# A change to a kernel

A Trainium2 kernel in raw Bass. Each change is traced through the code before it is run; then its result is given, and at the end why.

## The inputs

From the reference program:

~~~python
kernel_name = 'mk_perceiver_d1_seqx_r4_c18f9a'
~~~

The reference program's inputs, by name, type and shape:

~~~text
x: float32 [32, 64, 256]
ctx_1024: float32 [32, 1601, 256]
L0_xattn_W_Q: float32 [256, 256]
L0_xattn_b_Q: float32 [256]
L0_xattn_W_K: float32 [256, 256]
L0_xattn_b_K: float32 [256]
L0_xattn_W_V: float32 [256, 256]
L0_xattn_b_V: float32 [256]
L0_xattn_W_O: float32 [256, 256]
L0_xattn_b_O: float32 [256]
L0_attn_Win: float32 [256, 1024]
L0_attn_bin: float32 [1024]
L0_attn_Wx: float32 [512, 48]
L0_attn_bx: float32 [48]
L0_attn_Wdt: float32 [16, 512]
L0_attn_bdt: float32 [512]
L0_attn_A_log: float32 [512, 16]
L0_attn_Dp: float32 [512]
L0_attn_Wout: float32 [512, 256]
L0_attn_bout: float32 [256]
L0_ffn_router_w: float32 [8, 256]
L0_ffn_router_b: float32 [8]
L0_ffn_w1: float32 [8, 1024, 256]
L0_ffn_b1: float32 [8, 1024]
L0_ffn_w2: float32 [8, 256, 1024]
L0_ffn_b2: float32 [8, 256]
~~~

## The kernel

This version passes the check below. Parts that the changes do not touch are left out, as marked.

~~~python
import concourse.bass as bass
from concourse import mybir
from contextlib import ExitStack
F32 = mybir.dt.float32
F32R = mybir.dt.float32r
ACT = mybir.ActivationFunctionType
ALU = mybir.AluOpType
AX = mybir.AxisListType.X
P = 128
BATCH, LATENTS, DIM = 32, 64, 256
KEYS = 1601
TOK = BATCH * LATENTS
TT = TOK // P
KD = DIM // P
HEADS, HD = 16, 16
HPM = P // HD
# ... lines 17 to 26 stand in the diff
KI = INNER // P
EXPERTS, FF = 8, 1024
KF = FF // P
CHUNKS = [(0, 512), (512, 512), (1024, 512), (1536, KEYS - 1536)]
TILES = [(s, min(P, KEYS - s)) for s in range(0, KEYS, P)]
NT = len(TILES)
KEYS_EVEN = KEYS + KEYS % 2
VW = HD + 1
class Names:
    pass
def even(n):
    return n + n % 2
def column_tiles(v):
    return v.rearrange("(m p) -> p m", p=P)
def normalize_and_transpose(nc, tag, x_tok, xn, xn_T, ident, clear=None, load=None):
    with ExitStack() as ctx:
# ... lines 43 to 45 left out
        banks = [ctx.enter_context(nc.psum_tensor(f"{tag}_T{i}", [P, BANK], F32)) for i in range(8)]
# ... lines 47 to 53 left out
        GROUPS = 4
        GT = TT // GROUPS
# ... lines 56 to 64 left out
        def _(dve):
            def statistics(g):
# ... lines 67 to 72 left out
                nc.vector.tensor_scalar(rstd[:, g * GT:(g + 1) * GT], mean_var[:, g * GT:(g + 1) * GT, 1], EPS, None,
                                        ALU.add).then_inc(var_ready, 1)
            def normalize(g):
# ... lines 76 to 79 left out
                for t in range(g * GT, (g + 1) * GT):
                    nc.vector.tensor_scalar(xn[:, t, :], x_tok[:, t, :], mean_var[:, t, 0:1], rstd[:, t:t + 1],
                                            ALU.subtract, ALU.mult).then_inc(normed, 1)
            for g in range(GROUPS):
# ... lines 84 to 86 left out
            normalize(GROUPS - 1)
        @block.tensor
        def _(pe):
            for g in range(GROUPS):
# ... lines 91 to 97 left out
        def _(act):
# ... lines 99 to 101 left out
            def copy(g):
                for k in range(KD):
                    act.wait_ge(transposed, g * KD + k + 1)
                    nc.scalar.copy(xn_T[:, k, g * BANK:(g + 1) * BANK], banks[g * KD + k][:, :])
            for g in range(GROUPS):
# ... lines 107 to 109 left out
            copy(GROUPS - 2)
            copy(GROUPS - 1)
# ... lines 112 to 126 left out
def project_queries(nc, d, s, xn_T):
    with ExitStack() as ctx:
# ... lines 129 to 133 left out
        banks = [ctx.enter_context(nc.psum_tensor(f"q_bank{i}", [P, BANK], F32)) for i in range(4)]
# ... lines 135 to 138 left out
        copied = ctx.enter_context(nc.semaphore("q_copied"))
        block = ctx.enter_context(nc.Block())
        @block.sync
        def _(sp):
# ... lines 143 to 145 left out
            sp.dma_start(s.bk[:, :], column_tiles(d.b_K), allow_slow_non_contiguous=True).then_inc(loaded, 16)
        @block.gpsimd
        def _(pool):
# ... lines 149 to 158 left out
            nc.gpsimd.tensor_tensor(s.head_mask[:, :], tile_mask[:, 0:HPG], tile_mask[:, HPG:HPM], ALU.add) \
                .then_inc(mask_made, 1)
        @block.vector
        def _(dve):
            dve.wait_ge(loaded, 80)
            nc.vector.tensor_copy(s.wk_hi[:, :, :], wk[:, :, :]).then_inc(hi_made, 1)
            nc.vector.tensor_copy(s.wv_hi[:, :, :], wv[:, :, :]).then_inc(hi_made, 1)
            dve.wait_ge(hi_made, 2)
            for lo, whole, hi in ((s.wk_lo, wk, s.wk_hi), (s.wv_lo, wv, s.wv_hi)):
                nc.vector.tensor_tensor(lo[:, :, :], whole[:, :, :], hi[:, :, :].bitcast(F32), ALU.subtract) \
                    .then_inc(hi_made, 1)
            for v in s.values:
                nc.vector.memset(v[:, :, :, HD:VW], 1.0)
            n = 0
# ... lines 173 to 179 stand in the diff
                                              s.queries[natural, g, c * BANK:(c + 1) * BANK])
        @block.tensor
        def _(pe):
            pe.wait_ge(loaded, 80)
            n = 0
            for m in range(KD):
                for c in range(TOK // BANK):
                    if n >= 4:
                        pe.wait_ge(copied, 2 * (n - 3))
                    for k in range(KD):
                        last = nc.tensor.matmul(banks[n % 4][:, :], wq[:, k, m * P:(m + 1) * P],
                                                xn_T[:, k, c * BANK:(c + 1) * BANK],
                                                start=(k == 0), stop=(k == KD - 1))
                    last.then_inc(projected, 1)
                    n += 1
        @block.scalar
        def _(act):
            n = 0
            for m in range(KD):
# ... lines 199 to 205 stand in the diff
UNITS = []
waiting = []
for c in range(len(CHUNKS)):
    for unit in [("k", m, c) for m in range(KD)] + [("v", j) for j in (2 * c, 2 * c + 1) if 2 * j < NT]:
        UNITS += [unit] + waiting[:2]
        waiting = waiting[2:]
    UNITS += waiting
    waiting = [("max", pair, c) for pair in range(HEADS // 2)]
UNITS += waiting
UNITS += [("row", m) for m in range(KD)]
WORK_BANKS = 3
NU = len(UNITS)
UNITS += [None] * (-NU % WORK_BANKS)
PLACES = 4
SPREAD = NU - KD
BESIDE = [[[u for u in range(SPREAD) if u * PLACES * (NT - 1) // SPREAD == t * PLACES + i] for i in range(PLACES)]
          for t in range(NT)]
# ... lines 223 to 228 stand in the diff
    with ExitStack() as ctx:
        def sb(name, shape, dt=F32):
            return ctx.enter_context(nc.sbuf_tensor(name, shape, dt))
        def sem(name):
            return ctx.enter_context(nc.semaphore(name))
# ... lines 234 to 239 stand in the diff
        max_part = [sb(f"max_part{i}", [P, HEADS // 2, len(CHUNKS)]) for i in range(2)]
        neg_max = [sb(f"neg_max{i}", [P, HEADS // 2]) for i in range(2)]
        max_all = [sb(f"max_all{i}", [P, KD, BANK]) for i in range(2)]
        probs = [sb(f"probs{i}", [P, HEADS * LATENTS]) for i in range(2)]
        mixed = [sb(f"mixed{i}", [P, 4 * LATENTS]) for i in range(2)]
        work = [ctx.enter_context(nc.psum_tensor(f"work{i}", [P, BANK], F32)) for i in range(WORK_BANKS)]
        scores = [ctx.enter_context(nc.psum_tensor(f"scores{i}", [P, KD * BANK], F32)) for i in range(2)]
        acc = ctx.enter_context(nc.psum_tensor("acc", [P, BANK], F32))
        ctx_loaded = [sem(f"ctx_loaded{i}") for i in range(2)]
# ... lines 249 to 257 stand in the diff
        scores_ready = sem("scores_ready")
        scores_shifted = sem("scores_shifted")
        exp_done = sem("exp_done")
        probs_used = sem("probs_used")
        acc_copied = sem("acc_copied")
        mixed_stored = [sem(f"mixed_stored{i}") for i in range(2)]
        block = ctx.enter_context(nc.Block())
        NC = len(CHUNKS)
# ... lines 266 to 274 stand in the diff
                for c, (start, size) in enumerate(CHUNKS):
                    g = b * NC + c
                    if not isinstance(b, int) or g >= 2:
                        sp.wait_ge(lo_split, g - 1)
                    sp.dma_start(s.ctx_whole[c % 2][:, :, 0:size],
                                 d.ctx_T[bass.ds(b, 1), :, start:start + size]
                                 .rearrange("a (k p) s -> p (a k) s", p=P)).then_inc(ctx_loaded[c % 2], 16)
            load(0)
            with sp.Fori(1, batches) as b:
                load(b)
        @block.gpsimd
        def _(pool):
            def mask_queries(b, par, tokens):
                if not isinstance(b, int) or b >= 1:
                    pool.wait_ge(probs_used, (b - 1) * NT + CREDIT)
                    pool.wait_ge(q_split, b)
                for half in range(2):
                    two = slice(2 * half, 2 * half + 2)
                    shape = [P, 2, HPG, LATENTS]
                    q = tokens[:, two, :].rearrange("p g (a l) -> p g a l", a=1).to_broadcast(shape)
                    mask = s.head_mask[:, :].rearrange("p (b h a) -> p b h a", b=1, a=1).to_broadcast(shape)
                    nc.gpsimd.tensor_tensor(q_whole[:, two, :].rearrange("p g (h l) -> p g h l", h=HPG), q, mask,
                                            ALU.mult).then_inc(q_masked, 1)
                    nc.gpsimd.tensor_tensor(q_hi[par][:, two, :].rearrange("p g (h l) -> p g h l", h=HPG), q, mask,
                                            ALU.mult).then_inc(q_masked, 1)
                pool.wait_ge(q_masked, (b + 1) * 4)
                nc.gpsimd.tensor_tensor(q_lo[par][:, :, :], q_whole[:, :, :], q_hi[par][:, :, :].bitcast(F32),
                                        ALU.subtract).then_inc(q_split, 1)
            def split(b, c):
                n = even(CHUNKS[c][1])
# ... lines 305 to 317 stand in the diff
            if pairs:
                with pool.Fori(0, pairs) as i:
                    prepare(i * 2 + 1, 1)
                    prepare(i * 2 + 2, 0)
            prepare(batches - 1, 1, more=False)
        @block.vector
        def _(dve):
            def split(b, c):
                g = b * NC + c
                n = even(CHUNKS[c][1])
                dve.wait_ge(ctx_loaded[c % 2], (b * (NC // 2) + c // 2 + 1) * 16)
                if not isinstance(b, int) or g >= 2:
                    before = LAST_OF_CHUNK[c - 2] + (NU if c >= 2 else 0)
                    dve.wait_ge(unit_done, (b - 1) * NU + before + 1)
                nc.vector.tensor_copy(ctx_hi[c % 2][:, :, 0:n], s.ctx_whole[c % 2][:, :, 0:n]) \
# ... lines 333 to 352 stand in the diff
                        .then_inc(unit_evacuated, 1)
                    if u == SPREAD - 1:
                        wait_evacuated(dve, b, u)
                        nc.vector.tensor_reduce(neg_max[par][:, :], max_part[par][:, :, :], AX, ALU.max, negate=True) \
                            .then_inc(maxima_done, 1)
                else:
                    nc.vector.tensor_copy(max_all[par][:, UNITS[u][1], :], bank[:, :]).then_inc(unit_evacuated, 1)
            def prepare(b, par, units, more):
                for u in units:
                    if UNITS[u][0] != "v":
                        unit(b, par, u)
                    if u in LAST_OF_CHUNK:
                        c = LAST_OF_CHUNK.index(u) + 2
                        if c < NC:
                            split(b, c)
                        elif more:
                            split(b + 1, c - NC)
            def shift(b, par, t):
                n = b * NT + t
                rows = TILES[t][1]
                bank = scores[(par * NT + t) % 2][0:rows, :]
                dve.wait_ge(scores_ready, n + 1)
                nc.vector.tensor_tensor(bank, bank, max_all[par][0:rows, :, :].rearrange("p m n -> p (m n)"),
                                        ALU.add).then_inc(scores_shifted, 1)
            def attend(b, par, ahead, more=True):
                wait_evacuated(dve, b, NU - 1)
                shift(b, par, 0)
                for t in range(NT):
                    for place in range(PLACES):
                        if place == 1 and t + 1 < NT:
                            shift(b, par, t + 1)
                        if ahead:
                            prepare(b + 1, 1 - par, BESIDE[t][place], more)
            nc.vector.memset(acc[:, :], 0.0)
            split(0, 0)
            split(0, 1)
            prepare(0, 0, range(NU), True)
# ... lines 390 to 392 left out
                    attend(i * 2 + 1, 1, True)
            attend(batches - 2, 0, True, more=False)
            attend(batches - 1, 1, False)
        @block.scalar
        def _(act):
            def unit(b, par, u):
                if UNITS[u][0] == "k":
                    _, m, c = UNITS[u]
# ... lines 401 to 410 stand in the diff
                    rows = TILES[2 * j][1]
                    act.wait_ge(unit_done, b * NU + u + 1)
# ... lines 413 to 419 stand in the diff
                    slot = (par * NT + t) % 2
                    rows = TILES[t][1]
                    act.wait_ge(scores_shifted, n + 1)
                    act.wait_ge(probs_used, n + 1)
                    nc.scalar.activation(probs[slot][0:rows, :], scores[slot][0:rows, :], ACT.Exp,
                                         scale=1.0 / HD ** 0.5).then_inc(exp_done, 1)
                    if ahead:
                        for units in BESIDE[t]:
# ... lines 428 to 433 left out
                act.dma_start(d.mixed[bass.ds(b, 1), :, :].rearrange("a p n -> p a n"),
# ... lines 435 to 439 left out
            for u in range(NU):
# ... lines 441 to 450 left out
        def _(pe):
            def unit(b, par, u):
                if UNITS[u] is None:
                    return
                kind = UNITS[u][0]
                bank = work[u % WORK_BANKS]
                if not isinstance(b, int) or b * NU + u - WORK_BANKS >= 0:
                    if u >= WORK_BANKS:
                        wait_evacuated(pe, b, u - WORK_BANKS)
                    else:
                        wait_evacuated(pe, b - 1, min(u + len(UNITS) - WORK_BANKS, NU - 1))
                if kind == "k":
                    _, m, c = UNITS[u]
                    n = even(CHUNKS[c][1])
                    if m == 0:
                        pe.wait_ge(lo_split, b * NC + c + 1)
                    cols = slice(m * P, (m + 1) * P)
                    parts = [(w, x, k) for w, x in ((s.wk_hi, ctx_hi), (s.wk_hi, ctx_lo), (s.wk_lo, ctx_hi))
                             for k in range(KD)]
                    for i, (w, x, k) in enumerate(parts):
                        last = nc.tensor.matmul(bank[:, 0:n], w[:, k, cols], x[c % 2][:, k, 0:n],
                                                start=(i == 0), stop=(i == len(parts) - 1))
                elif kind == "v":
                    j = UNITS[u][1]
                    c = j // 2
                    for i, t in enumerate(range(2 * j, min(2 * j + 2, NT))):
                        start, rows = TILES[t]
                        at = start - CHUNKS[c][0]
                        parts = [(x, w, k) for k in range(KD)
                                 for x, w in ((ctx_hi, s.wv_hi), (ctx_hi, s.wv_lo), (ctx_lo, s.wv_hi))]
                        for n, (x, w, k) in enumerate(parts):
                            last = nc.tensor.matmul(bank[0:rows, i * DIM:(i + 1) * DIM],
                                                    x[c % 2][:, k, at:at + rows], w[:, k, :],
                                                    start=(n == 0), stop=(n == len(parts) - 1))
                elif kind == "max":
                    _, pair, c = UNITS[u]
# ... lines 487 to 493 stand in the diff
                else:
                    m = UNITS[u][1]
                    pe.wait_ge(maxima_done, b + 1)
                    for j in range(4):
                        last = nc.tensor.matmul(bank[:, j * P:(j + 1) * P],
                                                neg_max[par][:, 4 * m + j:4 * m + j + 1].to_broadcast([P, P]),
                                                s.ident[:, :], start=True, stop=True)
                last.then_inc(unit_done, 1)
            def score(b, par, t, m):
                start, rows = TILES[t]
                bank = scores[(par * NT + t) % 2]
# ... lines 505 to 511 stand in the diff
                                                keys[par][:, g, start:start + rows], q[par][:, g, :],
                                                start=(q is q_hi), stop=(q is q_lo))
                if m == KD - 1:
                    last.then_inc(scores_ready, 1)
            def mix(b, par, t, half):
                rows = TILES[t][1]
                if half == 0:
                    pe.wait_ge(exp_done, b * NT + t + 1 + CREDIT)
                if half == 0 and t == 0:
                    pe.wait_ge(acc_copied, b + 1)
                    wait_evacuated(pe, b, max(u for u in range(NU) if UNITS[u][0] == "v"))
                p = probs[(par * NT + t) % 2]
                for g in range(2 * half, 2 * half + 2):
                    for j in range(4):
                        h = 4 * g + j
                        last = nc.tensor.matmul(
                            acc[32 * j:32 * j + VW, par * DIM + g * LATENTS:par * DIM + (g + 1) * LATENTS],
                            s.values[par][0:rows, t, h, :], p[0:rows, h * LATENTS:(h + 1) * LATENTS],
# ... lines 530 to 532 left out
            def attend(b, par, ahead):
                for t in range(NT):
                    for place in range(PLACES):
                        if place < 2:
                            if t + 1 < NT:
                                score(b, par, t + 1, place)
                            elif ahead:
# ... lines 540 to 546 left out
            for u in range(NU):
# ... lines 548 to 556 left out
def attention_memory(nc, ctx):
    def sb(name, shape, dt=F32):
        return ctx.enter_context(nc.sbuf_tensor(name, shape, dt))
    s = Names()
    s.queries, s.head_mask, s.bk = sb("queries", [P, GROUPS, TOK]), sb("head_mask", [P, HPG]), sb("bk", [P, KD])
    s.wk_hi, s.wk_lo = sb("wk_hi", [P, KD, DIM], F32R), sb("wk_lo", [P, KD, DIM], F32R)
    s.wv_hi, s.wv_lo = sb("wv_hi", [P, KD, DIM], F32R), sb("wv_lo", [P, KD, DIM], F32R)
    s.ctx_whole = [sb(f"ctx_whole{i}", [P, KD, BANK]) for i in range(2)]
    s.values = [sb(f"values{i}", [P, NT, HEADS, VW]) for i in range(2)]
    return s
def attention_output(nc, d, s):
    with ExitStack() as ctx:
        def sb(name, shape, dt=F32):
            return ctx.enter_context(nc.sbuf_tensor(name, shape, dt))
        def sem(name):
            return ctx.enter_context(nc.semaphore(name))
        G = HEADS // 4
        PAIR = P // LATENTS
        CB = BANK // LATENTS
        CT = BANK // P
        mixed = sb("mixed_b", [P, BATCH, G, LATENTS])
        mixed_T = sb("mixed_T", [P, G, TOK])
        row_of = sb("row_of", [P, P, 32])
        inverse = sb("inverse", [P, G * LATENTS])
# ... lines 581 to 583 left out
        spread = [ctx.enter_context(nc.psum_tensor(f"o_spread{i}", [P, PAIR, G * LATENTS], F32)) for i in range(4)]
        outs = [ctx.enter_context(nc.psum_tensor(f"o_outs{i}", [P, BANK], F32)) for i in range(4)]
        loaded, cleared, sums_loaded = sem("o_loaded"), sem("o_cleared"), sem("o_sums_loaded")
        mixed_loaded = [sem(f"mixed_loaded{c}") for c in range(TOK // BANK)]
# ... lines 588 to 592 left out
        NCH = TOK // BANK
        @block.sync
        def _(sp):
            sp.dma_start(inverse[:, :], d.mixed.rearrange("b (j i) n -> b j i n", i=32)[:, :, HD, :]
                         .rearrange("b j n -> (b j) n")).then_inc(sums_loaded, 16)
            for c in range(NCH):
                batches = slice(c * CB, (c + 1) * CB)
# ... lines 600 to 602 left out
        def _(act):
            act.dma_start(bo[:, :], d.b_O.rearrange("(a n) -> a n", a=1).to_broadcast([P, DIM])).then_inc(loaded, 16)
            act.wait_ge(cleared, 2)
            for j in range(4):
                rows = slice(32 * j, 32 * j + HD)
# ... lines 608 to 612 left out
            for c in range(NCH):
                act.wait_ge(divided, CT * (c + 1))
                for g in range(G):
                    part = mixed_T[:, g, c * BANK:(c + 1) * BANK]
                    nc.scalar.activation(part, part, ACT.Identity, bias=bv[:, g:g + 1]).then_inc(biased, 1)
        @block.gpsimd
        def _(pool):
# ... lines 620 to 627 left out
            nc.gpsimd.tensor_tensor(s.x_tok[:, :, :], s.x_tok[:, :, :],
                                    bo[:, :].rearrange("p (a n) -> p a n", a=1).to_broadcast([P, TT, DIM]), ALU.add) \
# ... lines 630 to 659 left out
        def _(dve):
            def divide(c):
                dve.wait_ge(mixed_loaded[c], 16)
                for t in range(CT * c, CT * (c + 1)):
                    dve.wait_ge(spread_done, t + 1)
                    nc.vector.tensor_tensor(
                        mixed_T[:, :, t * P:(t + 1) * P].rearrange("p g (b l) -> p b g l", l=LATENTS),
                        mixed[:, PAIR * t:PAIR * (t + 1), :, :],
                        spread[t % 4][:, :, :].rearrange("p b (g l) -> p b g l", l=LATENTS), ALU.mult) \
                        .then_inc(divided, 1)
            def add(c):
                for t in range(CT * c, CT * (c + 1)):
                    dve.wait_ge(projected, t + 1)
                    nc.vector.tensor_tensor(s.x_tok[:, t, :], s.x_tok[:, t, :], outs[t % 4][:, 0:DIM], ALU.add) \
# ... lines 674 to 678 left out
            for c in range(NCH):
                if c + 1 < NCH:
                    divide(c + 1)
                add(c)
HALF = 1024
BC_COLS = 96
NCH = TOK // BANK
def ssm_weights(nc, ctx, s):
    def sb(name, shape):
        return ctx.enter_context(nc.sbuf_tensor(name, shape, F32))
# ... lines 689 to 711 left out
def ssm_projections(nc, d, s, xn_T):
    with ExitStack() as ctx:
        def sb(name, shape, dt=F32):
            return ctx.enter_context(nc.sbuf_tensor(name, shape, dt))
        def sem(name):
            return ctx.enter_context(nc.semaphore(name))
# ... lines 718 to 721 left out
        z = [sb(f"z{i}", [P, BANK]) for i in range(2)]
        log = [sb(f"log{i}", [P, BANK]) for i in range(RING)]
        lost = [sb(f"lost{i}", [P, BANK]) for i in range(RING)]
        banks = [ctx.enter_context(nc.psum_tensor(f"s_bank{i}", [P, BANK], F32)) for i in range(BANKS)]
# ... lines 726 to 733 left out
        def piece(n):
            m, c = divmod(n, NCH)
            return m, slice(c * BANK, (c + 1) * BANK)
# ... lines 737 to 749 left out
        def _(pool):
            def lose(n):
                m, cols = piece(n)
                pool.wait_ge(rounded, n + 1)
                nc.gpsimd.tensor_tensor(lost[n % RING][:, :], s.delta[:, m, cols], lost[n % RING][:, :],
                                        ALU.subtract).then_inc(lost_ready, 1)
# ... lines 756 to 764 left out
        def _(pe):
            def bank(n):
# ... lines 767 to 769 left out
                elif former >= DT:
                    pe.wait_ge(dt_raw, former - DT + 1)
                elif former >= XP:
                    pe.wait_ge(xp_done, former - XP + 1)
                elif former >= 0:
                    pe.wait_ge(xs_done, former + 1)
                return banks[n % BANKS]
            def from_tokens(n, m, cols):
                out = bank(n)
# ... lines 779 to 784 left out
            for c in range(NCH):
                cols = slice(c * BANK, (c + 1) * BANK)
                out = bank(XP + c)
# ... lines 788 to 792 left out
            for n in range(PIECES):
                m, cols = piece(n)
                out = bank(DT + n)
# ... lines 796 to 802 left out
        def _(act):
            for n in range(PIECES):
                m, cols = piece(n)
                act.wait_ge(filled, n + 1)
                nc.scalar.activation(s.xs[:, m, cols], banks[n % BANKS][:, :], ACT.Silu, bias=s.bin[:, m:m + 1]) \
                    .then_inc(xs_done, 1)
            for c in range(NCH):
                act.wait_ge(filled, XP + c + 1)
                nc.scalar.activation(xp[:, c * BANK:(c + 1) * BANK], banks[(XP + c) % BANKS][0:BC_COLS, :],
                                     ACT.Identity, bias=s.bx[:, 0:1]).then_inc(xp_done, 1)
            nc.scalar.activation(s.a[:, :, :], s.a[:, :, :], ACT.Exp)
            def raw(n):
                m, cols = piece(n)
                act.wait_ge(filled, DT + n + 1)
                nc.scalar.activation(s.dtx[:, m, cols], banks[(DT + n) % BANKS][:, :], ACT.Identity,
                                     bias=s.bdt[:, m:m + 1]).then_inc(dt_raw, 1)
# ... lines 819 to 826 left out
            for n in range(PIECES):
# ... lines 828 to 831 left out
                nc.scalar.activation(log[n % RING][:, :], s.delta[:, m, cols], ACT.Ln, bias=1.0).then_inc(dt_log, 1)
            for n in range(PIECES):
# ... lines 834 to 837 left out
                nc.scalar.activation(z[n % 2][:, :], banks[(Z + n) % BANKS][:, :], ACT.Silu,
                                     bias=s.bin[:, KI + m:KI + m + 1]).then_inc(z_done, 1)
        @block.vector
        def _(dve):
            def round_off(n):
                m, cols = piece(n)
                dve.wait_ge(dt_exp, n + 1)
                nc.vector.tensor_scalar(lost[n % RING][:, :], s.delta[:, m, cols], 1.0, -1.0, ALU.add, ALU.add) \
# ... lines 846 to 854 left out
            for n in range(PIECES):
# ... lines 856 to 858 left out
                nc.vector.scalar_tensor_tensor(l, v, 0.0, l, ALU.max, ALU.add).then_inc(clamped, 1)
# ... lines 860 to 864 left out
                nc.vector.tensor_tensor(delta, l, lost[n % RING][:, :], ALU.add).then_inc(dt_done, 1)
def ssm_scan(nc, d, s):
    with ExitStack() as ctx:
        def sb(name, shape, dt=F32):
            return ctx.enter_context(nc.sbuf_tensor(name, shape, dt))
        def sem(name):
            return ctx.enter_context(nc.semaphore(name))
# ... lines 872 to 888 left out
        def each_state(engine, half, body):
# ... lines 890 to 892 left out
            with engine.Fori(0, (STATE - 4) // 2) as i:
# ... lines 894 to 898 left out
        def _(sp):
# ... lines 900 to 902 left out
            for half in range(HALVES):
                cols = slice(half * HALF, (half + 1) * HALF)
                def load(n, par, r):
                    at_least(sp, hc_done, r - KI)
                    for i, dst in enumerate((b_all, c_all)):
                        sp.dma_start(dst[par][:, :], d.bc[i, bass.ds(n, 1), cols].to_broadcast([P, HALF])) \
# ... lines 909 to 917 left out
        def _(act):
            act.wait_ge(a_signed, 1)
            act.wait_ge(da_cut, KI)
            for half in range(HALVES):
                def decay(n, par, r):
                    for k in range(KI):
                        at_least(act, h_done, r + k + 1 - KI)
                        nc.scalar.activation(by_batch(da[k][:, :])[:, :, 1:],
                                             by_batch(s.delta[:, k, half * HALF:(half + 1) * HALF])[:, :, 1:],
                                             ACT.Exp, scale=s.a[:, k, bass.ds(n, 1)]).then_inc(da_done, 1)
# ... lines 928 to 941 left out
        def _(dve):
            def scan(r, k):
# ... lines 944 to 946 left out
                nc.vector.tensor_tensor_scan(h[k][:, :], da[k][:, :], dbx[k][:, :], 0.0,
                                             ALU.mult, ALU.add).then_inc(h_done, 1)
# ... lines 949 to 957 left out
            for half in range(HALVES):
                def states(n, par, r):
                    for k in range(KI):
# ... lines 961 to 963 left out
                        elif not isinstance(n, int) or n > 0:
# ... lines 965 to 967 left out
                for k in range(KI):
                    out = half * KI + k
                    cols = slice(half * HALF, (half + 1) * HALF)
                    yk = s.y[:, k, cols]
                    dve.wait_ge(summed, (half + 1) * STEPS - KI + k + 1)
                    nc.vector.scalar_tensor_tensor(yk, s.xs[:, k, cols], s.dp[:, k:k + 1], y[k][:, :],
                                                   ALU.mult, ALU.add).then_inc(y_added, 1)
# ... lines 975 to 978 left out
        def _(pe):
            for half in range(HALVES):
                def add_up(n, par, r):
                    for k in range(KI):
                        pe.wait_ge(hc_done, r + k + 1)
                        if half > 0 and isinstance(n, int) and n == 0:
                            pe.wait_ge(y_added, (half - 1) * KI + k + 1)
                        for c in range(HALF // BANK):
                            cols = slice(c * BANK, (c + 1) * BANK)
                            last = nc.tensor.matmul(y[k][:, cols], s.ident[:, :], hc[k % 2][:, cols],
                                                    start=(isinstance(n, int) and n == 0),
                                                    stop=(isinstance(n, int) and n == STATE - 1))
                        last.then_inc(summed, 1)
                each_state(pe, half, add_up)
def by_batch(a):
    return a.rearrange("p (b l) -> p b l", l=LATENTS)
def loads(half, n, par):
    return (n - par) * 16 + 32 + half * STATE * 16
def at_least(engine, semaphore, value):
    if not isinstance(value, int) or value > 0:
        engine.wait_ge(semaphore, value)
def ssm_output(nc, s):
    with ExitStack() as ctx:
        banks = [ctx.enter_context(nc.psum_tensor(f"out_bank{i}", [P, BANK], F32)) for i in range(4)]
# ... lines 1003 to 1007 left out
        def _(pool):
            for t in range(TT):
                nc.gpsimd.tensor_tensor(s.x_tok[:, t, :], s.x_tok[:, t, :], s.bout[:, :], ALU.add) \
# ... lines 1011 to 1021 left out
        def _(dve):
            for t in range(TT):
                dve.wait_ge(bias_added, t + 1)
                dve.wait_ge(projected, t + 1)
                nc.vector.tensor_tensor(s.x_tok[:, t, :], s.x_tok[:, t, :], banks[t % 4][:, 0:DIM], ALU.add) \
# ... lines 1027 to 1032 left out
def route(nc, d, s, xn, xn_T):
    with ExitStack() as ctx:
        def sb(name, shape, dt=F32):
            return ctx.enter_context(nc.sbuf_tensor(name, shape, dt))
        def sem(name):
            return ctx.enter_context(nc.semaphore(name))
        E = EXPERTS
# ... lines 1040 to 1042 left out
        earlier = sb("earlier", [P, P])
# ... lines 1044 to 1050 left out
        before = sb("before", [P, TT, E, E])
        same = sb("same", [P, TT, E, E])
# ... lines 1053 to 1066 left out
        bank = ctx.enter_context(nc.psum_tensor("r_bank", [P, TT * E], F32))
# ... lines 1068 to 1091 left out
        def _(pool):
# ... lines 1093 to 1107 left out
            for t in range(TT):
                for i in range(2):
                    nc.gpsimd.indirect_dma_start(d.rows, bass.IndirectOffsetOnAxis(s.row[:, i, t:t + 1], 0),
# ... lines 1111 to 1113 left out
        def _(pe):
            pe.wait_ge(loaded, 32)
            for t in range(TT):
                for k in range(KD):
                    last = nc.tensor.matmul(bank[:, t * E:(t + 1) * E], xn_T[:, k, t * P:(t + 1) * P], rw[:, k, :],
# ... lines 1119 to 1130 left out
        def _(dve):
# ... lines 1132 to 1148 left out
            then(nc.vector.tensor_tensor(L, bank[:, :].rearrange("p (t e) -> p t e", e=E), across(rb[:, :], te), ALU.add))
            then(nc.vector.tensor_reduce(top[:, :], L, AX, ALU.max))
            nc.vector.tensor_tensor(coef[:, :, :], L, over(top[:, :], te), ALU.subtract).then_inc(shifted, 1)
            nc.vector.tensor_tensor(before[:, :, :, :], across(L, tee), over(L, tee), ALU.is_gt)
# ... lines 1153 to 1155 left out
            then(nc.vector.tensor_tensor(before[:, :, :, :], before[:, :, :, :], same[:, :, :, :], ALU.add))
            then(nc.vector.tensor_reduce(place[:, :, :], before[:, :, :, :], AX, ALU.add))
# ... lines 1158 to 1161 left out
            then(nc.vector.tensor_reduce(total[:, :], coef[:, :, :], AX, ALU.add))
# ... lines 1163 to 1166 left out
            for t in range(TT):
                then(nc.vector.tensor_tensor(counts[:, t + 1, :], counts[:, t, :], total_bank[:, t * E:(t + 1) * E],
                                             ALU.add))
# ... lines 1170 to 1172 left out
            then(nc.vector.tensor_reduce(n_blocks[:, :], filled[:, :, :], AX, ALU.add))
            then(nc.vector.tensor_tensor(starts[:, :, :], lower[:, :, :], across(n_blocks[:, :], [P, E, E]), ALU.mult))
            then(nc.vector.tensor_reduce(start[:, :], starts[:, :, :], AX, ALU.add))
            then(nc.vector.tensor_tensor(ends[:, :], start[:, :], n_blocks[:, :], ALU.add))
            be = [P, BLOCKS, E]
            then(nc.vector.tensor_tensor(passed[:, :, :], over(block_index[:, :], be), across(ends[:, :], be), ALU.is_ge))
            then(nc.vector.tensor_reduce(block_f[:, :], passed[:, :, :], AX, ALU.add))
            nc.vector.tensor_scalar(s.block_expert[:, :], block_f[:, :], float(E - 1), None, ALU.min)
            then(nc.vector.tensor_scalar(start[:, :], start[:, :], float(SLOTS), None, ALU.mult))
            then(nc.vector.tensor_tensor(place[:, :, :], counts[:, 0:TT, :], across(start[:, :], te), ALU.add))
            then(nc.vector.tensor_tensor(place[:, :, :], place[:, :, :],
                                         prefix_bank[:, :].rearrange("p (t e) -> p t e", e=E), ALU.add))
            FAR = float(BLOCKS * SLOTS)
            for i, (away, pick) in enumerate(((FAR, ALU.min), (-FAR, ALU.max))):
                then(nc.vector.tensor_scalar(masked[:, :, :], chosen[:, :, :], -away, away, ALU.mult, ALU.add))
                then(nc.vector.tensor_tensor(masked[:, :, :], masked[:, :, :], place[:, :, :], ALU.add))
# ... lines 1189 to 1192 left out
                then(nc.vector.tensor_reduce(s.weight[:, i, :], hit[:, :, :], AX, ALU.add))
def experts(nc, d, s):
    with ExitStack() as ctx:
        def sb(name, shape, dt=F32):
            return ctx.enter_context(nc.sbuf_tensor(name, shape, dt))
        def sem(name):
            return ctx.enter_context(nc.semaphore(name))
# ... lines 1200 to 1217 left out
        up = [ctx.enter_context(nc.psum_tensor(f"up{i}", [P, BANK], F32)) for i in range(QUARTERS)]
        turned = ctx.enter_context(nc.psum_tensor("turned", [P, BANK], F32))
        down = [ctx.enter_context(nc.psum_tensor(f"down{i}", [P, BANK], F32)) for i in range(ST)]
# ... lines 1221 to 1231 left out
        def each_block(engine, body):
# ... lines 1233 to 1235 left out
            with engine.Fori(0, pairs) as i:
# ... lines 1237 to 1241 left out
        def _(sp):
            def load(j, par, more):
                e = sp.value_load(s.block_expert[0:1, bass.ds(j, 1)], min_val=0, max_val=EXPERTS - 1)
                at_least(sp, w1_split, j - 1)
                at_least(sp, w2_split, j - 1)
                sp.dma_start(w1[par][:, :, :], d.w1_T[bass.ds(e, 1), :, :].rearrange("a (k p) f -> p (a k) f", p=P)) \
                    .then_inc(w_loaded[par], 16)
                sp.dma_start(w2[par][:, :, :], d.w2_T[bass.ds(e, 1), :, :].rearrange("a (k p) n -> p (a k) n", p=P)) \
                    .then_inc(w_loaded[par], 16)
                at_least(sp, rows_turned, j - 1)
                sp.dma_start(rows[par][:, :, :], d.rows[bass.ds(j * SLOTS, SLOTS), :]
# ... lines 1253 to 1258 left out
        def _(pool):
            def split(j, par, more):
                pool.wait_ge(w1_hi_done, j + 1)
                nc.gpsimd.tensor_tensor(w1_lo[par][:, :, :], w1[par][:, :, :], w1_hi[par][:, :, :].bitcast(F32),
                                        ALU.subtract).then_inc(w1_split, 1)
            each_block(pool, split)
        @block.vector
        def _(dve):
            def prepare(j, par, part):
# ... lines 1268 to 1271 left out
                elif part == 1:
                    nc.vector.tensor_copy(w2_hi[par][:, :, :], w2[par][:, :, :]).then_inc(w2_hi_done, 1)
                    e = dve.value_load(s.block_expert[0:1, bass.ds(j, 1)], min_val=0, max_val=EXPERTS - 1)
                    nc.vector.tensor_copy(b1[par][:, :], b1_all[:, bass.ds(e, 1), :].rearrange("p a k -> p (a k)")) \
                        .then_inc(b1_chosen, 1)
                elif part == 2:
                    dve.wait_ge(w2_hi_done, j + 1)
                    nc.vector.tensor_tensor(w2_lo[par][:, :, :], w2[par][:, :, :], w2_hi[par][:, :, :].bitcast(F32),
                                            ALU.subtract).then_inc(w2_split, 1)
                else:
                    dve.wait_ge(x_hi_done, j + 1)
                    nc.vector.tensor_tensor(x_lo[par][:, :, :], turned[:, :].rearrange("p (k n) -> p k n", k=KD),
                                            x_hi[par][:, :, :].bitcast(F32), ALU.subtract).then_inc(x_split, 1)
            def compute(j, par, more):
                for q in range(QUARTERS):
                    dve.wait_ge(gelu_done, (j * QUARTERS + q + 1) * FQ)
                    part = slice(q * FQ, (q + 1) * FQ)
                    nc.vector.tensor_copy(h_hi[:, part, :], hidden[:, part, :]).then_inc(h_hi_done, 1)
                    dve.wait_ge(h_hi_done, j * QUARTERS + q + 1)
                    nc.vector.tensor_tensor(h_lo[:, part, :], hidden[:, part, :], h_hi[:, part, :].bitcast(F32),
                                            ALU.subtract).then_inc(h_split, 1)
                    if more:
                        prepare(j + 1, 1 - par, q)
                e = dve.value_load(s.block_expert[0:1, bass.ds(j, 1)], min_val=0, max_val=EXPERTS - 1)
                at_least(dve, y_stored[par], (j - par) * 8)
                for t in range(ST):
                    dve.wait_ge(down_done, j * ST + t + 1)
                    nc.vector.tensor_tensor(y[par][:, t:t + 1, :], down[t][:, 0:DIM].rearrange("p (a n) -> p a n", a=1),
                                            b2_all[:, bass.ds(e, 1), :], ALU.add).then_inc(y_done, 1)
# ... lines 1301 to 1305 left out
        def _(act):
# ... lines 1307 to 1309 left out
            def store(j, par):
                act.wait_ge(y_done, (j + 1) * ST)
                act.dma_start(d.results[bass.ds(j * SLOTS, SLOTS), :].rearrange("(t p) n -> p t n", p=P), y[par][:, :, :]) \
                    .then_inc(y_stored[par], 16)
            def compute(j, par, more):
                act.wait_ge(b1_chosen, j + 1)
                for f in range(KF):
# ... lines 1317 to 1319 left out
                    nc.scalar.activation(hidden[:, f, :], up[q][:, i * SLOTS:(i + 1) * SLOTS], ACT.Gelu,
                                         bias=b1[par][:, f:f + 1]).then_inc(gelu_done, 1)
                if more:
                    rows_hi(j + 1, 1 - par)
                if not isinstance(j, int) or j > 0:
# ... lines 1325 to 1331 left out
        def _(pe):
# ... lines 1333 to 1340 left out
            def compute(j, par, more):
                pe.wait_ge(w1_split, j + 1)
                pe.wait_ge(x_split, j + 1)
                for f in range(KF):
# ... lines 1345 to 1347 left out
                    cols = slice(f * P, (f + 1) * P)
# ... lines 1349 to 1355 left out
                if more:
# ... lines 1357 to 1371 left out
def combine(nc, d, s):
    with ExitStack() as ctx:
# ... lines 1374 to 1380 left out
        def _(pool):
            for n in range(2 * TT):
                t, i = divmod(n, 2)
                at_least(pool, added, n - RING + 1)
                nc.gpsimd.indirect_dma_start(fetched[n % RING][:, :], None, d.results,
                                             bass.IndirectOffsetOnAxis(s.row[:, i, t:t + 1], 0)) \
                    .then_inc(fetched_sem[n % RING], 16)
        @block.vector
        def _(dve):
            for n in range(2 * TT):
# ... lines 1391 to 1393 left out
                nc.vector.scalar_tensor_tensor(s.x_tok[:, t, :], fetched[n % RING][:, :], s.weight[:, i, t:t + 1],
                                               s.x_tok[:, t, :], ALU.mult, ALU.add).then_inc(added, 1)
# ... lines 1396 to 1420 left out
            def sb(name, shape):
                return inner.enter_context(nc.sbuf_tensor(name, shape, F32))
# ... lines 1423 to 1463 left out
def build(nc, shapes):
    def array(name):
        return nc.dram_tensor(f"in_{name}", shapes[name], F32, kind="ExternalInput").ap()
# ... lines 1467 to 1478 left out
    d.rows = nc.dram_tensor("scratch_rows", (BLOCKS * SLOTS, DIM), F32).ap()
    d.results = nc.dram_tensor("scratch_results", (BLOCKS * SLOTS, DIM), F32).ap()
    d.out = nc.dram_tensor("out", (TOK, DIM), F32, kind="ExternalOutput").ap()
    perceiver(nc, d)
def kernel(**inputs):
# ... lines 1484 to 1489 left out
    return r.results[0]["out"].reshape(BATCH, LATENTS, DIM)
~~~

## The check

Each version is built for the chip and then run in the instruction-level simulator with its race detector on. The run must end, and the outputs must be finite and agree with the reference within bounds. A version can fail by a data race, a semaphore race, a deadlock, NaN or inf, wrong values, a read of memory that it has not written, or a refusal by the build. The simulator fills memory that was never written with NaN and refuses most reads of bytes that still belong to an earlier tile.

## Change 1, to the kernel above

~~~diff
--- before.py
+++ after.py
@@ -17,10 +17,10 @@
 GROUPS, HPG = HEADS // 4, 4
 SIDE = HPG * HD
 GCOLS = HPG * LATENTS
-def sides(g):
-    natural = slice((g % 2) * SIDE, (g % 2 + 1) * SIDE)
-    other = slice((1 - g % 2) * SIDE, (2 - g % 2) * SIDE)
-    return natural, other
+def lo_side(g):
+    return slice((g % 2) * SIDE, (g % 2 + 1) * SIDE)
+def hi_side(g):
+    return lo_side(g + 1)
 BANK = 512
 EPS = 1e-5
 INNER, STATE, RANK = 512, 16, 16
@@ -173,7 +173,7 @@
             for m in range(KD):
                 for c in range(TOK // BANK):
                     for g in (2 * m, 2 * m + 1):
-                        natural, other = sides(g)
+                        natural, other = lo_side(g), hi_side(g)
                         n += 1
                         dve.wait_ge(copied, n)
                         nc.vector.tensor_copy(s.queries[other, g, c * BANK:(c + 1) * BANK],
@@ -199,7 +199,7 @@
                 for c in range(TOK // BANK):
                     act.wait_ge(projected, n + 1)
                     for g in (2 * m, 2 * m + 1):
-                        natural, other = sides(g)
+                        natural, other = lo_side(g), hi_side(g)
                         nc.scalar.activation(s.queries[natural, g, c * BANK:(c + 1) * BANK], banks[n % 4][natural, :],
                                              ACT.Identity, bias=bq[natural, m:m + 1]).then_inc(copied, 1)
                     n += 1
@@ -223,6 +223,8 @@
 BESIDE[-1][-1] = list(range(SPREAD, NU))
 LAST_OF_CHUNK = [max(u for u in range(NU) if UNITS[u][0] == "v" and UNITS[u][1] // 2 == c)
                  for c in range(len(CHUNKS))]
+K_UNITS = [u for u in range(NU) if UNITS[u][0] == "k"]
+KRING = 2
 CREDIT = 2
 STORE_CREDIT = 16
 def attention(nc, d, s, batches=BATCH):
@@ -234,6 +236,8 @@
         ctx_hi = [sb(f"ctx_hi{i}", [P, KD, BANK], F32R) for i in range(2)]
         ctx_lo = [sb(f"ctx_lo{i}", [P, KD, BANK], F32R) for i in range(2)]
         keys = [sb(f"keys{i}", [P, GROUPS, KEYS_EVEN], F32R) for i in range(2)]
+        k_whole = [sb(f"k_whole{i}", [P, BANK]) for i in range(KRING)]
+        k_hi = [sb(f"k_hi{i}", [P, BANK], F32R) for i in range(KRING)]
         q_whole = sb("q_whole", [P, GROUPS, GCOLS])
         q_hi = [sb(f"q_hi{i}", [P, GROUPS, GCOLS], F32R) for i in range(2)]
         q_lo = [sb(f"q_lo{i}", [P, GROUPS, GCOLS], F32R) for i in range(2)]
@@ -249,9 +253,10 @@
         hi_split = sem("hi_split")
         lo_split = sem("lo_split")
         unit_done = sem("unit_done")
-        key_hi_done = sem("key_hi_done")
+        keys_hi = sem("keys_hi")
+        keys_lo = sem("keys_lo")
         unit_evacuated = sem("unit_evacuated")
-        values_copied = sem("values_copied")
+        unit_copied = sem("unit_copied")
         maxima_done = sem("maxima_done")
         q_masked = sem("q_masked")
         q_split = sem("q_split")
@@ -266,9 +271,12 @@
         n_v = sum(u is not None and u[0] == "v" for u in UNITS)
         pairs = (batches - 1) // 2
         def wait_evacuated(engine, b, u):
-            of_engine = [i for i in range(NU) if (UNITS[i][0] == "v") == (UNITS[u][0] == "v")]
-            engine.wait_ge(values_copied if UNITS[u][0] == "v" else unit_evacuated,
-                           b * len(of_engine) + of_engine.index(u) + 1)
+            copied = UNITS[u][0] in ("k", "v")
+            of_engine = [i for i in range(NU) if (UNITS[i][0] in ("k", "v")) == copied]
+            engine.wait_ge(unit_copied if copied else unit_evacuated, b * len(of_engine) + of_engine.index(u) + 1)
+        def wait_keys(engine, b, u):
+            engine.wait_ge(keys_hi, b * len(K_UNITS) + K_UNITS.index(u) + 1)
+            engine.wait_ge(keys_lo, (b * len(K_UNITS) + K_UNITS.index(u) + 1) * 2)
         @block.sync
         def _(sp):
             def load(b):
@@ -305,13 +313,34 @@
                 pool.wait_ge(hi_split, b * NC + c + 1)
                 nc.gpsimd.tensor_tensor(ctx_lo[c % 2][:, :, 0:n], s.ctx_whole[c % 2][:, :, 0:n],
                                         ctx_hi[c % 2][:, :, 0:n].bitcast(F32), ALU.subtract).then_inc(lo_split, 1)
+            def split_keys(b, par, u, before):
+                _, m, c = UNITS[u]
+                start, n = CHUNKS[c][0], even(CHUNKS[c][1])
+                i = K_UNITS.index(u)
+                wait_evacuated(pool, b, u)
+                for g in (2 * m, 2 * m + 1):
+                    side = lo_side(g)
+                    pool.wait_ge(*before)
+                    nc.gpsimd.tensor_tensor(keys[par][side, g, start:start + n], k_whole[i % KRING][side, 0:n],
+                                            k_hi[i % KRING][side, 0:n].bitcast(F32), ALU.subtract) \
+                        .then_inc(keys_lo, 1)
+                    before = (keys_lo, (b * len(K_UNITS) + i) * 2 + g % 2 + 1)
+                return before
             def prepare(b, par, more=True):
-                mask_queries(b, par, s.queries[:, :, bass.ds(b * LATENTS, LATENTS)])
-                for c in range(2, NC):
-                    split(b, c)
-                if more:
-                    for c in range(2):
-                        split(b + 1, c)
+                before = (lo_split, b * NC + 2)
+                for u in range(NU):
+                    if UNITS[u][0] == "k":
+                        before = split_keys(b, par, u, before)
+                    if u == K_UNITS[KD - 1]:
+                        pool.wait_ge(*before)
+                        mask_queries(b, par, s.queries[:, :, bass.ds(b * LATENTS, LATENTS)])
+                        before = (q_split, b + 1)
+                    if u in LAST_OF_CHUNK:
+                        c = LAST_OF_CHUNK.index(u) + 2
+                        if c < NC or more:
+                            pool.wait_ge(*before)
+                            split(b + c // NC, c % NC)
+                            before = (lo_split, (b + c // NC) * NC + c % NC + 1)
             split(0, 0)
             split(0, 1)
             prepare(0, 0)
@@ -333,20 +362,20 @@
                     .then_inc(hi_split, 1)
             def unit(b, par, u):
                 kind = UNITS[u][0]
-                dve.wait_ge(unit_done, b * NU + u + 1)
+                if kind == "k":
+                    wait_evacuated(dve, b, u)
+                else:
+                    dve.wait_ge(unit_done, b * NU + u + 1)
                 bank = work[u % WORK_BANKS]
                 if kind == "k":
                     _, m, c = UNITS[u]
                     start, size = CHUNKS[c]
                     n = even(size)
+                    i = K_UNITS.index(u)
                     for g in (2 * m, 2 * m + 1):
-                        natural, other = sides(g)
-                        dve.wait_ge(key_hi_done, b * GROUPS * NC + c * GROUPS + g + 1)
-                        low = nc.vector.scalar_tensor_tensor(
-                            keys[par][other, g, start:start + n], bank[natural, 0:n], s.bk[natural, m:m + 1],
-                            keys[par][natural, g, start:start + n].bitcast(F32), ALU.add, ALU.subtract)
-                        if g % 2 == 1:
-                            low.then_inc(unit_evacuated, 1)
+                        high = nc.vector.tensor_copy(keys[par][hi_side(g), g, start:start + n],
+                                                     k_hi[i % KRING][lo_side(g), 0:n].bitcast(F32))
+                    high.then_inc(keys_hi, 1)
                 elif kind == "max":
                     _, pair, c = UNITS[u]
                     nc.vector.reduce_max(max_part[par][:, pair, c:c + 1], bank[:, 0:CHUNKS[c][1]], AX) \
@@ -401,10 +430,14 @@
                     start, size = CHUNKS[c]
                     n = even(size)
                     act.wait_ge(unit_done, b * NU + u + 1)
-                    for g in (2 * m, 2 * m + 1):
-                        natural, other = sides(g)
-                        nc.scalar.activation(keys[par][natural, g, start:start + n], work[u % WORK_BANKS][natural, 0:n],
-                                             ACT.Identity, bias=s.bk[natural, m:m + 1]).then_inc(key_hi_done, 1)
+                    i = K_UNITS.index(u)
+                    if not isinstance(b, int) or b > 0 or i >= KRING:
+                        act.wait_ge(keys_hi, b * len(K_UNITS) + i + 1 - KRING)
+                        act.wait_ge(keys_lo, (b * len(K_UNITS) + i + 1 - KRING) * 2)
+                    nc.scalar.activation(k_hi[i % KRING][:, 0:n], work[u % WORK_BANKS][:, 0:n],
+                                         ACT.Identity, bias=s.bk[:, m:m + 1])
+                    nc.scalar.activation(k_whole[i % KRING][:, 0:n], work[u % WORK_BANKS][:, 0:n],
+                                         ACT.Identity, bias=s.bk[:, m:m + 1]).then_inc(unit_copied, 1)
                 elif UNITS[u][0] == "v":
                     j = UNITS[u][1]
                     tiles = min(2, NT - 2 * j)
@@ -413,7 +446,7 @@
                     nc.scalar.copy(
                         s.values[par][0:rows, 2 * j:2 * j + tiles, :, 0:HD],
                         work[u % WORK_BANKS][0:rows, 0:tiles * DIM].rearrange("p (t h e) -> p t h e", t=tiles, h=HEADS)) \
-                        .then_inc(values_copied, 1)
+                        .then_inc(unit_copied, 1)
             def attend(b, par, ahead):
                 for t in range(NT):
                     n = b * NT + t
@@ -487,7 +520,7 @@
                     start, size = CHUNKS[c]
                     if pair == 0:
                         pe.wait_ge(q_split, b + 1)
-                        wait_evacuated(pe, b, UNITS.index(("k", KD - 1, c)))
+                        wait_keys(pe, b, UNITS.index(("k", KD - 1, c)))
                     g, at = pair // 2, (pair % 2) * P
                     last = nc.tensor.matmul(bank[:, 0:even(size)], q_hi[par][:, g, at:at + P],
                                             keys[par][:, g, start:start + even(size)], start=True, stop=True)
@@ -505,7 +538,7 @@
                 if m == 0:
                     pe.wait_ge(exp_done, b * NT + t + 1)
                     if t == 0:
-                        wait_evacuated(pe, b, UNITS.index(("k", KD - 1, NC - 1)))
+                        wait_keys(pe, b, UNITS.index(("k", KD - 1, NC - 1)))
                 for g in (2 * m, 2 * m + 1):
                     for q in (q_hi, q_lo):
                         last = nc.tensor.matmul(bank[0:rows, g * GCOLS:(g + 1) * GCOLS],
~~~

### Trace

1. Hunks in order.
- `sides` becomes `lo_side` and `hi_side`.
- Both query-projection loops unpack the new names.
- `K_UNITS` and `KRING = 2` are added.
- SBUF gains `k_whole` (F32) and `k_hi` (F32R), two each of [128, 512].
- Semaphores `key_hi_done` and `values_copied` go; `keys_hi`, `keys_lo` and `unit_copied` come.
- `wait_evacuated` is regrouped into k/v against max/row; `wait_keys` is new.
- Pool gains `split_keys`, and its `prepare` is reordered with a `before` chain.
- The DVE k unit becomes two copies; ACT's k unit becomes two full-height activations.
- ACT's v unit increments `unit_copied`.
- PE's max and score waits become `wait_keys`.

2. Sides. For g=0, `lo_side` is 0:64 and `hi_side(0)=lo_side(1)` is 64:128. For g=1 they are 64:128 and 0:64. These are the old natural and other, so the query hunks change nothing. In keys the halves swap roles: high parts now sit on the far side, low parts on the near side. Does the dot product survive? `s.queries` holds the same values on both sides, and `head_mask` adds mask columns 0:4 and 4:8, so rows h and h+4 are treated alike. The contraction over 128 partitions still gives q·(hi+lo).

3. Unit numbering. Chunk 0 gives units 0,1 (k) and 2,3 (v). Chunk 1 has k at 4,7 and v at 10,13; chunk 2 has k at 16,19 and v at 22,25; chunk 3 has k at 28,31 and v at 34. Max units end at 46, rows are 47 and 48, so NU=49 and the list is padded to 51. `K_UNITS`=[0,1,4,7,16,19,28,31] and `LAST_OF_CHUNK`=[3,13,25,34]. There are 8 k and 7 v, so `unit_copied` rises 15 per batch; `unit_evacuated` rises 34.

4. Do the increments match? ACT adds one per k (on the second activation) and one per v. DVE adds to `unit_evacuated` only for max and row, since the k branch adds `keys_hi` instead. The last max, u=46, waits inside its own group. ACT's loop at lines 428–433 is left out; its `unit` body handles both kinds, as it did before.

5. Work-bank release. PE unit 3 waits for unit 0: `unit_copied >= 1`, after both ACT reads. DVE no longer reads that bank for k, so ACT alone frees it. Unit 0 of the next batch waits min(48,48), unit 1 waits min(49,48), unit 2 waits min(50,48). All mean row 48, whose DVE predecessors 46 and 47 are in the same queue. Only the second activation signals; the Trainium skill page on PSUM calls the ScalarE queue strict FIFO, so the earlier activation is ahead of it. Nothing on ACT reads those outputs.

6. The ring. i=2 (u=4) waits `keys_hi >= 1` and `keys_lo >= 2`: unit 0 has been consumed by DVE and by both Pool ops. i=7 waits 6 and 12. In batch b, i=0 waits 8b-1 and 16b-2, covering i=6 of the former batch, which used slot 0. Correct. DVE's first copy has no increment; the second carries it, on a strict FIFO queue.

7. Pool's chain; the GPSIMD page warns that cores run on past one another. Batch 0: `before=(lo_split,2)`, met by split(0,0) and split(0,1). u=0: `keys_lo` waits become 1 after g=0, then 2. u=1: 3, then 4. Then the mask, `before=(q_split,1)`; u=3 waits it and splits chunk 2, giving `lo_split` 3. u=13 gives 4; u=25 has c=4, so split(1,0) and 5; u=34 split(1,1) and 6. Batch 1 starts by waiting 1*4+2=6. Matches. For the last batch c=4,5 are skipped and `before` stays unchanged. Each increment is ordered behind the last, so no `keys_lo` wait is met by a mixture.

8. Could the reordering deadlock? The mask for b now follows k units 0 and 1 of b. Those need `lo_split` for chunk 0, made in the former `prepare`, then ACT's copies. `BESIDE` puts u at place u: tile t holds 4t to 4t+3. PE unit 5 (tile 1) waits `q_split` and keys 0,1. ACT copies those after exp of tile 0; DVE copies them at tile 0 places 0 and 1, the second after shift(1), which needs score(1) only. Pool then masks; its `probs_used >= (b-1)*13+2` means batch b-2 is mixed, already behind PE. ACT unit 16 (tile 4) needs keys of unit 4, behind split(b,2) on Pool, which needs DVE's u=3 split, tile 0. Unit 28 (tile 7) needs 16, behind split(b,3), DVE tile 3. PE unit 39 (tile 9) needs 31, behind split(b+1,0), DVE tile 6. Every wait points to an earlier tile, so no cycle forms.

9. Reuse of `keys[par]`. Batch b overwrites what PE scored in b-2. ACT waits `unit_done` of (b,u), incremented by a matmul after those scores; TensorE matmuls complete in program order. DVE and Pool wait `unit_copied`, behind that. So both writers are ordered behind the old reads. For readers, max pair 0 of chunk c and score t=0 call `wait_keys` on the m=1 unit, requiring both counts. The two writers touch opposite partition halves.

10. Coverage. Chunk 3 uses n=66; both activations write 0:66 and keys reach 1536+66=1602=`KEYS_EVEN`. PE wrote `bank[:, 0:66]`. No unwritten column is read.

11. Legality. Pool reads only SBUF, both inputs starting at the same side, and writes F32R by subtract, the form used for `ctx_lo`. DVE's copy has one SBUF input, so the two-quadrant hang clause does not apply. ACT reads PSUM with bias `s.bk[:, m:m+1]`, matching 128 partitions.

12. Space. The attention list in bytes: queries 32768, mask and bias 24, weights 8192, ctx_whole 8192, values 28288, ctx hi/lo 16384, keys 51264, q 20480, maxima 320, max_all 8192, probs 8192, mixed 2048: 184344. The ring adds 8192: 192536. If `x_tok` (16384) and `ident` (512) are resident, 209432 against about 212992. About 3.5 KiB remains, with line 1396 onward left out; this is the one open risk for the build.

13. Lines left out might still name `sides` or a removed semaphore; nothing printed does.

14. Weighing: the riskiest new access is ACT overwriting `k_hi`/`k_whole` while Pool's subtract may read them; `act.wait_ge(keys_lo, (b * len(K_UNITS) + i + 1 - KRING) * 2)` closes it. Counts, order and values agree. The forecast is a pass, with space as the residual doubt.

Verdict before the run: it passes the check (chance of passing: 83 in 100).

### Result

The version passed the check.

## Why change 1 passed

A near version failed with a data race:

~~~text
RaceCondition: Serialization hazard (Pool instruction with Q7 core 4 writing SBUF partitions 64-79 then Pool instruction with Q7 core 0 writing SBUF partitions 64-79): the earlier instruction is Pool instruction #14 and engine Pool is only synchronized with Pool instructions through #13 when the current instruction issues; two Q7 cores both reading, or both writing, the same 16 SBUF partitions at the same time can corrupt data and hang the Pool engine (seen on trn2 hardware). Make the Pool engine wait for the earlier instruction's completion before it issues the current one.
Earlier instruction:
[cut]
~~~

From that version to this one (the hunks that bear on the fault; 9 others are left out):

~~~diff
--- before.py
+++ after.py
@@ -312,27 +314,32 @@
                 nc.gpsimd.tensor_tensor(ctx_lo[c % 2][:, :, 0:n], s.ctx_whole[c % 2][:, :, 0:n],
                                         ctx_hi[c % 2][:, :, 0:n].bitcast(F32), ALU.subtract).then_inc(lo_split, 1)
-            def split_keys(b, par, u):
+            def split_keys(b, par, u, before):
                 _, m, c = UNITS[u]
                 start, n = CHUNKS[c][0], even(CHUNKS[c][1])
                 i = K_UNITS.index(u)
-                pool.wait_ge(key_hi_done, (b * len(K_UNITS) + i + 1) * 2)
+                wait_evacuated(pool, b, u)
                 for g in (2 * m, 2 * m + 1):
-                    natural, other = sides(g)
-                    low = nc.gpsimd.tensor_tensor(keys[par][other, g, start:start + n],
-                                                  k_whole[i % KRING][natural, 0:n],
-                                                  keys[par][natural, g, start:start + n].bitcast(F32), ALU.subtract)
-                low.then_inc(key_split, 1)
+                    side = lo_side(g)
+                    pool.wait_ge(*before)
+                    nc.gpsimd.tensor_tensor(keys[par][side, g, start:start + n], k_whole[i % KRING][side, 0:n],
+                                            k_hi[i % KRING][side, 0:n].bitcast(F32), ALU.subtract) \
+                        .then_inc(keys_lo, 1)
+                    before = (keys_lo, (b * len(K_UNITS) + i) * 2 + g % 2 + 1)
+                return before
             def prepare(b, par, more=True):
+                before = (lo_split, b * NC + 2)
                 for u in range(NU):
                     if UNITS[u][0] == "k":
-                        split_keys(b, par, u)
+                        before = split_keys(b, par, u, before)
                     if u == K_UNITS[KD - 1]:
+                        pool.wait_ge(*before)
                         mask_queries(b, par, s.queries[:, :, bass.ds(b * LATENTS, LATENTS)])
+                        before = (q_split, b + 1)
                     if u in LAST_OF_CHUNK:
                         c = LAST_OF_CHUNK.index(u) + 2
-                        if c < NC:
-                            split(b, c)
-                        elif more:
-                            split(b + 1, c - NC)
+                        if c < NC or more:
+                            pool.wait_ge(*before)
+                            split(b + c // NC, c % NC)
+                            before = (lo_split, (b + c // NC) * NC + c % NC + 1)
             split(0, 0)
             split(0, 1)
~~~

The easiest place to break is Pool's first half-height subtract. By the settled rule, a Pool instruction's Q7 cores are counted from its operand's start partition. A full-height `ctx_lo` split therefore reaches partitions 64-79 through core 4, and an operand starting at 64 reaches them through core 0. The GPSIMD page says consecutive Pool instructions are no barrier between cores. The message gives the deciding rule: Pool must wait for the earlier instruction before issuing the next.

In the near version `split_keys` waited only on `key_hi_done`. For unit 0 that chain leads back to `lo_split` 1, the first split. Nothing covered `split(0, 1)`, and g=0 then wrote `keys[par][other, ...]`, partitions 64 to 127. Instruction #14 is likely `split(0, 1)`, with #13 `split(0, 0)`; this fits "only synchronized with Pool instructions through #13".

Here `before = (lo_split, b * NC + 2)` with `pool.wait_ge(*before)` demands both splits. For batch 0 that is 2. The g=1 half, which starts at 64, also waits for `keys_lo` 1. The mask and later splits pass through the same `before`. The printed Pool arithmetic of the earlier kernel's attention block was full height, so its core map never shifted there.

The trace in hindsight. The forecast was right. Step 7 decided it: it walked the `before` chain through 2, 1, 2, 3, 4, `q_split` 1, then `lo_split` 3 to 6, and these recount correctly. It cited cores running past one another, but never noted that an operand starting at 64 shifts the core map, which is the hazard. Step 14 ranked the ACT ring overwrite as riskiest instead; its wait is sound.

Step 8 is false in "Every wait points to an earlier tile": DVE's unit 0 copy waits on ACT's unit 0 copy in the same tile 0. The dependencies still run forward.

Step 12 guessed that `x_tok` and `ident` are resident, and steps 4 and 13 touched left-out lines. The pass settles that the build fits, the names resolve and the simulator meets no deadlock. A chip run: not run.

To carry over. When half-height Pool instructions starting at partition 64 join full-height ones on the same partitions, check that a wait that covers the earlier instruction's completion, or an explicit drain, stands before each issue, because the Q7 cores are counted from the operand's start.
